# A change to a kernel

A Trainium2 kernel in raw Bass. Each change is traced through the code before it is run; then its result is given, and at the end why.

## The inputs

From the reference program:

~~~python
kernel_name = 'mk_gnn_preln_d4_gnn_r8_98f856'
~~~

The reference program's inputs, by name, type and shape:

~~~text
x: float32 [6250, 256]
src: int32 [100000]
dst: int32 [100000]
edge_type_11: int32 [100000]
L0_gnn_W_l: float32 [256, 256]
L0_gnn_W_r: float32 [256, 256]
L0_gnn_att: float32 [4, 64]
L0_gnn_bias: float32 [256]
L0_gnn_W1: float32 [256, 256]
L0_gnn_b1: float32 [256]
L0_gnn_W2: float32 [256, 256]
L0_gnn_b2: float32 [256]
L0_gnn_gamma1: float32 [256]
L0_gnn_beta1: float32 [256]
L0_gnn_gamma2: float32 [256]
L0_gnn_beta2: float32 [256]
L1_gnn_weight: float32 [256, 256]
L1_gnn_bias: float32 [256]
L1_gnn_alpha: float32 [11, 1]
L2_gnn_W1_msg: float32 [256, 256]
L2_gnn_b1_msg: float32 [256]
L2_gnn_W1_self: float32 [256, 256]
L2_gnn_b1_self: float32 [256]
L2_gnn_W2_msg: float32 [256, 256]
L2_gnn_b2_msg: float32 [256]
L2_gnn_W2_self: float32 [256, 256]
L2_gnn_b2_self: float32 [256]
L3_gnn_W_u: float32 [8, 256]
L3_gnn_b_u: float32 [8]
L3_gnn_W_v: float32 [8, 256]
~~~

## The kernel

This version passes the check below. Parts that the changes do not touch are left out, as marked.

~~~python
from contextlib import ExitStack
import numpy as np
import concourse.bass as bass
from concourse import mybir
F32 = mybir.dt.float32
I32 = mybir.dt.int32
BF16 = mybir.dt.bfloat16
ALU = mybir.AluOpType
ACT = mybir.ActivationFunctionType
AX = mybir.AxisListType
P = 128
N, D, E = (6250, 256, 100000)
NT = -(-N // P)
NP = NT * P
# ... lines 15 to 17 left out
PAIRS = ET // 2
NV = PAIRS + NT - 1
S = 2 * NV
SB = -(-S // P)
SP_ = SB * P
VP = SP_ // 2
VG = 4
NU = NV // VG
# ... lines 26 to 32 stand in the diff
RELS = 11
LN_EPS = BN_EPS = 1e-05
BIG = 1e+30
GT = 7
# ... lines 37 to 40 left out
class Count:
    def __init__(self, sem):
        self.sem, self.base = (sem, 0)
class U:
    def __init__(self, val, c):
        self.val, self.c = (val, c)
class Turn:
    def __init__(self, val, c, total, inside):
        self.val, self.c, self.total, self.inside = val, c, total, inside
    def has(self, lag):
        return self.inside or 0 <= self.c - lag < self.total
    def at(self, lag):
        return U(self.val - lag, self.c - lag)
def turns(eng, total, body, lag, steady=None, written_out=False):
# ... lines 55 to 70 left out
def build(nc, t, out):
    with ExitStack() as top:
        made = {}
        def own(name):
            made[name] = made.get(name, 0) + 1
            return name if made[name] == 1 else f'{name}_{made[name]}'
        def sb(name, shape, dt=F32, ctx=top):
            return ctx.enter_context(nc.sbuf_tensor(own(name), shape, dt))
        def bank(name, ctx):
            return ctx.enter_context(nc.psum_tensor(own(name), [P, 512], F32))
# ... lines 81 to 87 stand in the diff
        def part(region, at, shape):
            n = int(np.prod(shape))
            v = region[:, at:at + n]
            if len(shape) == 2:
                v = v.rearrange('p (a b) -> p a b', b=shape[1])
            elif len(shape) == 3:
                v = v.rearrange('p (a b c) -> p a b c', b=shape[1], c=shape[2])
            return v
        A256, B256, C256 = (tiles(A, D), tiles(B, D), tiles(C, D))
        ident = sb('ident', [P, P])
        iota = sb('iota', [P, P])
        gidx = sb('gidx', [P, ET], I32)
        rel = sb('rel', [P, S])
# ... lines 101 to 106 stand in the diff
        nmr = sb('nmr', [P, NT])
        deg = sb('deg', [P, NT])
# ... lines 109 to 111 left out
        def dram(name, shape, dt=F32):
            return nc.dram_tensor(name, shape, dt).ap()
        T0, T1, T2, T3 = (dram(f'table{i}', [NP, D]) for i in range(4))
# ... lines 115 to 119 left out
        et_d = dram('edge_tile_of_step', [P, SB])
        wgt_d = dram('weights_by_step', [P, S])
# ... lines 122 to 133 stand in the diff
        tr_full = [sem(f's_tr_full{b}') for b in (0, 1)]
        lhs_full = [sem(f's_lhs_full{b}') for b in (0, 1)]
        mid_full = [sem(f's_mid_full{b}') for b in (0, 1)]
# ... lines 137 to 143 stand in the diff
        slot_kept = [sem(f's_slot_kept{b}') for b in range(RING)]
        aux_full = [sem(f's_aux_full{b}') for b in (0, 1)]
        aux_free = [sem(f's_aux_free{b}') for b in (0, 1)]
        ping, pong, stats_done = (sem('s_ping'), sem('s_pong'), sem('s_stats'))
# ... lines 148 to 154 stand in the diff
        def of_visits(eng, table, v0, regs, top):
            eng.load(regs, table[0:1, bass.ds(v0, len(regs))])
            return [eng.snap(r, min_val=0, max_val=top) for r in regs]
        def registers(eng, name, n):
            name = own(f'r_{name}')
            return [eng.alloc_register(f'{name}_{k}') for k in range(n)]
        def at_tile(view, v):
            return view[:, bass.ds(v, 1), :].rearrange('p a c -> p (a c)')
# ... lines 163 to 173 left out
        with ExitStack() as ctx:
            pss = [bank(f'ps_m{i}', ctx) for i in range(2)]
            keys_i = part(A, 0, [ET]).bitcast(I32)
            keys = part(A, 800, [PAIRS])
# ... lines 178 to 197 left out
            with phase() as block:
# ... lines 199 to 249 left out
                def _(v):
# ... lines 251 to 268 left out
                    v.tensor_tensor(keys, keys, lane, ALU.add).then_inc(own_v, 1)
                    v.wait_ge(own_v, 1)
                    v.sem_inc(own_v, -1)
                    v.tensor_scalar(step_i, step_i, 1, None, ALU.logical_shift_right).then_inc(own_v, 1)
# ... lines 273 to 275 left out
                    v.wait_ge(own_v, 1)
# ... lines 277 to 282 stand in the diff
                        v.sem_inc(own_v, -1)
                    v.tensor_tensor(ntf, visit, pair, ALU.subtract)
                    v.tensor_scalar(pair, pair, float(PAIRS - 1), None, ALU.min).then_inc(own_v, 1)
# ... lines 286 to 305 left out
                    for c in range(SB):
# ... lines 307 to 311 left out
                        v.tensor_copy(visits[0:1, 1, c * 64:(c + 1) * 64], pss[1][0:1, 2 * P:3 * P].rearrange('p (k two) -> p k two', two=2)[:, :, 0]).then_inc(own_v, 1)
# ... lines 313 to 315 left out
                    v.tensor_scalar(visits[0:1, 4, :], visits[0:1, 1, :], 2 * RG0 - 1, None, ALU.bitwise_and)
# ... lines 317 to 323 stand in the diff
                    v.tensor_scalar(visits[0:1, 3, :], visits[0:1, 1, :], 1, None, ALU.logical_shift_right).then_inc(own_v, 1)
# ... lines 325 to 327 left out
                    v.wait_ge(hot_full[1], 1)
                    v.sem_inc(hot_full[1], -1)
# ... lines 330 to 367 left out
                def _(te):
# ... lines 369 to 387 left out
                        te.transpose(pss[0][:, 2 * P:3 * P], wrow[:, c, :], ident[:, :]).then_inc(tr_full[0], 1)
# ... lines 389 to 398 stand in the diff
                            v.bn_stats(st[:, bass.ds(u.val, 1), :].rearrange('p a c -> p (a c)'), at_tile(view, u.val))
# ... lines 400 to 431 left out
                    def _(a):
# ... lines 433 to 439 stand in the diff
                mb = sb('mid_bias', [P, 2], F32, ctx) if mid_bias else None
                hs = sb('src_tile', [P, 2, nsrc, D], F32, ctx)
# ... lines 442 to 444 left out
                psO = [bank(f'psO{b}', ctx) for b in (0, 1)]
                psM = [bank(f'psM{b}', ctx) for b in (0, 1)]
# ... lines 447 to 452 stand in the diff
                        sp.sem_inc(aux_full[0], 1)
                        sp.sem_inc(aux_full[1], 1)
                        if save:
                            for g in range(GT):
                                sp.wait_ge(s_add.sem, 2 + (g + 1) * GT + s_add.base)
                                for table, view in save:
                                    sp.dma_start(table[g * GT * P:(g + 1) * GT * P, :].rearrange('(t p) c -> p t c', p=P), view[:, g * GT:(g + 1) * GT, :]).then_inc(s_st.sem, 16)
                                    s_st.base += 16
                            sp.wait_ge(s_st.sem, s_st.base)
# ... lines 462 to 556 left out
                    def _(v):
# ... lines 558 to 579 left out
                        elif self_stages:
# ... lines 581 to 587 left out
                            for t_ in turns(v, NT, 8, 3):
# ... lines 589 to 593 left out
                                    total(t_.at(1))
# ... lines 595 to 601 stand in the diff
                        def _(g):
                            gpsimd(g, rows)
                s_add.base += NT + 2
        def ln_pre(view, keep=None):
            def pre(a, u, hs):
# ... lines 607 to 615 left out
        def segment_softmax(LG, logits, heads, room, peak=None, beside=None, by_step=False):
# ... lines 617 to 628 left out
            with ExitStack() as ctx:
                carry = sb('carry', [P, SB, 3, H], F32, ctx)
                dstrow = sb('dstrow', [P, SB, P], F32, ctx)
                ps = [bank(f'ps_s{b}', ctx) for b in (0, 1)]
# ... lines 633 to 637 left out
                        def _(sp):
                            if h0 == 0:
                                load(sp, dstrow[:, :, :], dst_d.rearrange('p (c e) -> p c e', e=P))
                                if by_step:
                                    load(sp, valid, step_d.rearrange('p (c e) -> p c e', e=P))
                                    load(sp, etcol, et_d, allow_slow_non_contiguous=True)
                                loaded(sp)
                                sp.sem_inc(aux_full[0], 1)
# ... lines 646 to 874 left out
                        def _(a):
                            if beside:
                                beside(a)
                            for h in range(H):
                                a.wait_ge(ping, 1)
                                a.sem_inc(ping, -1)
                                x = a.activation(RL[:, h], RL[:, h], ACT.Exp)
                            x.then_inc(hot_full[0], 1)
# ... lines 883 to 886 left out
        def rows_count(name, n=2):
            return [Count(sem(f's_rows_{name}{b}')) for b in range(n)]
        def add_visits(v, u, regs, acc, ps, width, nbank):
            nt = of_visits(v, node_of, u.val * VG, regs, NT - 1)
            for j in range(VG):
                v.wait_ge(step_full, 1)
                v.sem_inc(step_full, -1)
                v.wait_ge(s_add.sem, u.val * VG + (j + nbank) + s_add.base)
                dst_ = at_tile(acc, nt[j])
                v.tensor_tensor(dst_, dst_, ps[(u.c * VG + j) % nbank][:, 0:width], ALU.add).then_inc(s_add.sem, 1)
        def zero_acc(v, acc_flat, nbank):
            v.memset(acc_flat, 0.0).then_inc(own_v, 1)
            v.wait_ge(own_v, 1)
            v.sem_inc(own_v, -1)
# ... lines 901 to 908 stand in the diff
                if keep:
                    keep(u, b)
# ... lines 911 to 917 stand in the diff
                sp.sem_inc(ring_free[b], 1)
            for b in range(ring):
                sp.sem_inc(ring_free[b], 1)
# ... lines 921 to 928 left out
        def gather(g, table, rows_of, s_rows, ring, per, free, idx):
# ... lines 930 to 934 left out
            def fetch(u):
                at = u.c % ring * wide
                for half in (0, 1):
# ... lines 938 to 940 left out
                    for j in range(per):
                        column = at + half * per + j
                        g.indirect_dma_start(out=rows_of(b * per + j), out_offset=None, in_=table, in_offset=bass.IndirectOffsetOnAxis(ap=idx[:, column:column + 1], axis=0)).then_inc(s_rows[b].sem, 16)
            for t_ in turns(g, steps, ring, 1):
# ... lines 945 to 947 left out
                if t_.has(0):
# ... lines 949 to 963 stand in the diff
                if own:
# ... lines 965 to 970 left out
                def beside(u):
                    return u.c % 2 == 0 and (not isinstance(u.val, int) or u.val // 2 < NT)
                with phase() as block:
                    @block.sync
                    def _(sp):
# ... lines 976 to 980 left out
                        if own:
                            load(sp, W[:, :, :], kchunks(t[own[1]]))
                            load(sp, ownb[:, :], bcast_row(t[own[2]]))
                        if weighted or fold or own:
# ... lines 985 to 991 stand in the diff
                            b = u.c // 2 % 2
                            if beside(u):
                                a.wait_ge(src_free[b], 1)
                                a.sem_inc(src_free[b], -1)
                                a.dma_start(parts[:, b, 0:CHAINS, :], scat.rearrange('(k n) c -> n k c', k=CHAINS)[bass.ds(u.val * (P // 2), P), :, :]).then_inc(s_load[b].sem, 16)
                        def own_fill(u):
                            if beside(u):
                                a.activation(h_tile[:, :], at_tile(own[0], u.val // 2), ACT.Copy).then_inc(mid_full[0], 1)
                        def own_copyT(u):
                            if beside(u):
                                a.wait_ge(tr_full[0], 1)
                                a.sem_inc(tr_full[0], -1)
                                a.activation(hT[:, :, :].rearrange('p k n -> p (k n)'), psH[:, 0:2 * P], ACT.Copy).then_inc(lhs_full[0], 1)
# ... lines 1005 to 1010 left out
                        if fold:
                            for t_ in turns(a, 2 * NT, 4, 0, written_out=True):
# ... lines 1013 to 1034 stand in the diff
                                te.sem_inc(mid_full[0], -1)
                                for k in (0, 1):
                                    x = te.transpose(psH[:, k * P:(k + 1) * P], h_tile[:, k * P:(k + 1) * P], ident[:, :])
                                x.then_inc(tr_full[0], 1)
                        def own_mm(u):
                            if beside(u):
                                te.wait_ge(lhs_full[0], 1)
                                te.sem_inc(lhs_full[0], -1)
                                for k in (0, 1):
                                    x = te.matmul(psW[:, 0:D], hT[:, k, :], W[:, k, :], start=k == 0, stop=k == 1)
                                x.then_inc(res_full[0], 1)
# ... lines 1046 to 1055 stand in the diff
                                te.sem_inc(aux_full[1], -1)
                            for t_ in turns(te, NU, 2, 0, written_out=True):
                                multiply(t_.at(0))
# ... lines 1059 to 1068 stand in the diff
                        if fold:
                            s_add_start(v, NB)
# ... lines 1071 to 1077 stand in the diff
                            else:
                                for j in range(GS):
# ... lines 1080 to 1086 stand in the diff
                                v.sem_inc(res_full[0], -1)
                                v.tensor_tensor(at_tile(own[0], u.val // 2), psW[:, 0:D], ownb[:, :], ALU.add)
# ... lines 1089 to 1093 left out
                        def fold_add(u):
                            if beside(u):
# ... lines 1096 to 1102 stand in the diff
                                v.sem_inc(own_v, -1)
# ... lines 1104 to 1136 stand in the diff
            if fold:
                for b in (0, 1):
                    s_load[b].base += 16 * len(range(b, NT, 2))
        def attention_fetch0(LG, attc, room):
            G = part(room, 0, [RG0 * EG, D])
            rows_by = part(room, RG0 * EG * D, [2, GS * P // 2]).bitcast(BF16)
            spread = part(room, RG0 * EG * D + GS * P, [2, GS * P])
            s_rows = rows_count('att0_', RG0)
            s_keep = [Count(sem(f's_keep{b}')) for b in range(RG0)]
            s_row_in = [sem(f's_row_in{b}') for b in (0, 1)]
            row_free = [sem(f's_row_free{b}') for b in (0, 1)]
            with ExitStack() as ctx:
                idx = sb('gather_rows', [P, 2 * RG0 * EG], I32, ctx)
# ... lines 1150 to 1154 left out
                with phase() as block:
                    @block.sync
                    def _(sp):
                        sp.wait_ge(ping, 1)
                        sp.sem_inc(ping, -1)
                        for h in range(HEADS0):
                            load(sp, attc[h % 2 * 64:h % 2 * 64 + 64, h // 2, h:h + 1], t['L0_gnn_att'][h:h + 1, :].rearrange('a c -> c a'), allow_slow_non_contiguous=True)
                        loaded(sp)
                        sp.sem_inc(pong, 1)
                        def keep(u, b):
# ... lines 1165 to 1171 stand in the diff
                    @block.scalar
                    def _(a):
                        def rows_in(u):
# ... lines 1175 to 1179 left out
                            a.dma_start(rows_by[:, b, :], rrow_d[bass.ds(u.val * 2, GS), :].rearrange('(a q) e -> a (q e)', a=1).partition_broadcast(P).rearrange('p a e -> p (a e)')).then_inc(s_row_in[b], 16)
# ... lines 1181 to 1191 left out
                    def _(te):
                        regs = registers(te, 'nt_att0', VG)
                        def fetch_xr(u):
# ... lines 1195 to 1198 left out
                            nt = te.snap(regs[u.c % VG], min_val=0, max_val=NT - 1)
# ... lines 1200 to 1238 left out
                    def _(v):
# ... lines 1240 to 1251 left out
                        def hots(u):
                            if u.c % VG:
                                return
                            b = u.c // VG % 2
                            v.wait_ge(s_row_in[b], 16)
                            v.sem_inc(s_row_in[b], -16)
                            v.tensor_scalar(spread[:, b, :], rows_by[:, b, :], lane_no[:, 0:1], None, ALU.is_equal).then_inc(hot_ready[b], 1)
# ... lines 1259 to 1261 left out
                        def feats(u):
# ... lines 1263 to 1266 left out
                            slot = v.snap(slots[u.c % VG], min_val=0, max_val=2 * RG0 - 1)
                            group = v.snap(groups[u.c % VG], min_val=0, max_val=NEG)
# ... lines 1269 to 1295 left out
                        for b in (0, 1):
                            v.wait_ge(aux_free[b], 1)
                            v.sem_inc(aux_free[b], -1)
                            v.wait_ge(row_free[b], 1)
# ... lines 1300 to 1314 stand in the diff
                with phase() as block:
                    @block.sync
                    def _(sp):
                        pairs = registers(sp, f'pair_in_{name}', VG)
                        def back(u):
                            b = u.c % LB
                            pair = of_visits(sp, pair_of, u.val * VG, pairs, PAIRS - 1)
                            sp.wait_ge(back_free[b], 1)
# ... lines 1323 to 1350 left out
                    def _(te):
                        def multiply(u):
# ... lines 1353 to 1357 left out
                            for j in range(VG):
# ... lines 1359 to 1365 left out
                                x.then_inc(step_full, 1)
# ... lines 1367 to 1369 left out
                    def _(v):
                        regs = registers(v, f'nt_{name}', VG)
# ... lines 1372 to 1377 stand in the diff
                        for b in (0, 1):
                            v.sem_inc(slot_kept[b], 1)
                        zero_acc(v, acc_flat, NB)
                        def scale(u):
                            b, lb = (u.c % 2, u.c % LB)
                            pair = of_visits(v, pair_of, u.val * VG, pairs, PAIRS - 1)
                            v.wait_ge(s_back_in[lb], 16 * VG)
                            v.sem_inc(s_back_in[lb], -16 * VG)
# ... lines 1386 to 1412 left out
        def grp(view, u, n=GT):
            return view[:, bass.ds(u.val * n, n), :]
        def column_norm(Y, gamma, beta, finish, scale_, gb, beside=None):
# ... lines 1416 to 1423 left out
                    def _(sp):
                        load(sp, gb[:, 0, :], bcast_row(gamma))
                        load(sp, gb[:, 1, :], bcast_row(beta))
                        if beside:
                            beside(sp)
                        sp.wait_ge(s_in.sem, s_in.base)
                        sp.sem_inc(aux_full[0], 1)
                    @block.gpsimd
                    def _(g):
                        g.memset(ones[:, 0, :], 1.0).then_inc(own_p, 1)
                        g.wait_ge(own_p, 1)
                        g.sem_inc(own_p, -1)
                        g.affine_select(out=ones[:, 1, :], in_=ones[:, 0, :], compare_op=ALU.is_ge, fill=0.0, base=TAIL - 1, pattern=[[0, P]], channel_multiplier=-1).then_inc(own_p, 1)
                        g.wait_ge(own_p, 1)
                        g.sem_inc(own_p, -1)
                        g.sem_inc(hot_full[0], 1)
# ... lines 1440 to 1535 left out
        def scatter_pass(SUP, room, table):
            Q = 4
            NQ = S // Q
            RB = 4
# ... lines 1540 to 1553 left out
                earlier = sb('earlier', [P, 2, Q], F32, ctx)
                idx = sb('idx', [P, RB, Q], I32, ctx)
# ... lines 1556 to 1725 left out
        def attention_fetch3(LG, SV, rows_room, T_room):
# ... lines 1727 to 1738 left out
            with ExitStack() as ctx:
                idx = sb('gather_rows', [P, 2 * R3 * GS], I32, ctx)
                psS = [bank(f'psS{b}', ctx) for b in (0, 1)]
                with phase() as block:
# ... lines 1743 to 1767 left out
                    def _(g):
                        gather(g, T4, lambda k: G[:, k, :], s_rows, R3, GS, free3, idx)
                    @block.scalar
                    def _(a):
                        def rows_in(u):
                            b = u.c % 2
                            a.wait_ge(row_free[b], 1)
                            a.sem_inc(row_free[b], -1)
                            a.dma_start(rows_by[:, b, :], rrow_d[bass.ds(u.val * GS, GS), :].rearrange('(a q) e -> a (q e)', a=1).partition_broadcast(P).rearrange('p a e -> p (a e)')).then_inc(s_row_in[b], 16)
                        for t_ in turns(a, NU, 2, 0, written_out=True):
                            rows_in(t_.at(0))
# ... lines 1779 to 1794 left out
                    def _(v):
# ... lines 1796 to 1802 left out
                        def hots(u):
                            b = u.c % 2
                            v.wait_ge(s_row_in[b], 16)
                            v.sem_inc(s_row_in[b], -16)
                            v.tensor_scalar(spread[:, b, :], rows_by[:, b, :], lane_no[:, 0:1], None, ALU.is_equal).then_inc(hot_full[b], 1)
# ... lines 1808 to 1833 left out
                        steady = (NU - first) // R3 * R3
# ... lines 1835 to 1889 left out
        with ExitStack() as L0:
            LG = sb('logits0', [P, SP_, HEADS0], F32, L0)
            attc = sb('att_cols', [P, 2, HEADS0], F32, L0)
# ... lines 1893 to 1901 stand in the diff
                with phase() as block:
                    @block.sync
                    def _(sp):
                        def group(u):
                            sp.wait_ge(src_free[0], 1)
                            sp.sem_inc(src_free[0], -1)
                            sp.dma_start(xl[:, :, :], T0[bass.ds(u.val * (GT * P), GT * P), :].rearrange('(t p) c -> p t c', p=P)).then_inc(s_load[0].sem, 16)
                        for t_ in turns(sp, GT, GT, 0):
                            group(t_.at(0))
                        sp.wait_ge(s_zero.sem, s_zero.base)
# ... lines 1912 to 1923 left out
                    def _(v):
                        v.sem_inc(src_free[0], 1)
# ... lines 1926 to 1931 stand in the diff
                            v.tensor_scalar(x2[:, :, 0:1], hit, -1.0, BIG, ALU.add, ALU.mult).then_inc(own_v, 1)
# ... lines 1933 to 2019 left out
        dense_loop(1, D, w_ffn, copy_pre, post_ffn, mid_bias=True, nrows=1, prepare=(norm_mult, norm_shift))
# ... lines 2021 to 2034 left out
        def post_support(v, u, ps, rows):
# ... lines 2036 to 2043 stand in the diff
                def norm(u):
                    x = a.activation(at_tile(A256, u.val), at_tile(B256, u.val), ACT.Relu, bias=nmr[:, bass.ds(u.val, 1)], scale=rstd[:, bass.ds(u.val, 1)])
                    if u.c % GT == GT - 1:
                        x.then_inc(res_full[0], 1)
                for t_ in turns(a, NT, GT, 0):
                    norm(t_.at(0))
            @block.sync
            def _(sp):
                for g in range(GT):
                    sp.wait_ge(res_full[0], 1)
                    sp.sem_inc(res_full[0], -1)
# ... lines 2055 to 2063 stand in the diff
                load(sp, rows[:, 0, :], bcast_row(t[f'L2_gnn_b{k}_msg']))
# ... lines 2065 to 2076 stand in the diff
            v.scalar_tensor_tensor(out=y, in0=rows[:, 0, :], scalar=dg, in1=y, op0=ALU.mult, op1=ALU.add).then_inc(own_v, 1)
# ... lines 2078 to 2095 stand in the diff
            LG3 = sb('logits3', [P, SP_, HEADS3], F32, L3)
            SV = sb('dst_scores', [P, NT, HEADS3], F32, L3)
# ... lines 2098 to 2104 left out
            def post_uv(v, u, ps, rows):
                v.tensor_tensor(H4[:, bass.ds(u.val, 1), D:WT].rearrange('p a c -> p (a c)'), ps[:, 0:HEADS3], rows[:, 0, 0:HEADS3], ALU.add)
                return v.tensor_copy(at_tile(SV, u.val), ps[:, HEADS3:2 * HEADS3])
            dense_loop(1, 2 * HEADS3, w_uv, pre_uv, post_uv, nrows=1, save=[(T4, H4)])
# ... lines 2109 to 2115 stand in the diff
                    @block.vector
                    def _(v):
                        def final(u):
                            acc = ACC3[:, bass.ds(u.val * GT, GT), :]
                            v.tensor_scalar(rd[:, :, :], acc[:, :, D:WT], 0.5, None, ALU.max).then_inc(own_v, 1)
# ... lines 2121 to 2175 left out
~~~

## The check

Each version is built for the chip and then run in the instruction-level simulator with its race detector on. The run must end, and the outputs must be finite and agree with the reference within bounds. A version can fail by a data race, a semaphore race, a deadlock, NaN or inf, wrong values, a read of memory that it has not written, or a refusal by the build. The simulator fills memory that was never written with NaN and refuses most reads of bytes that still belong to an earlier tile.

## Change 1, to the kernel above

~~~diff
--- before.py
+++ after.py
@@ -26,7 +26,7 @@
 GS = 2 * VG
 EG = 4
 NEG = ET // EG
-RG, RG0 = (6, 8)
+RG, RG0 = (12, 8)
 EROWS = ET - (SB - 1) * P
 HEADS0, HEADS3 = (4, 8)
 WT = D + HEADS3
@@ -81,7 +81,7 @@
         def sem(name):
             return top.enter_context(nc.semaphore(name))
         A = sb('regionA', [P, NT * 264])
-        B = sb('regionB', [P, NT * 265])
+        B = sb('regionB', [P, NT * 266])
         C = sb('regionC', [P, NT * 264])
         def tiles(region, width, cols=None):
             return region[:, 0:NT * width].rearrange('p (t c) -> p t c', c=width)
@@ -101,6 +101,7 @@
         visits = sb('visits', [1, 5, VP], I32)
         node_of, pair_of, slot_of, group_of, slot0_of = (visits[0:1, k, :] for k in range(5))
         visits_by = sb('visits_by_group', [1, NEG], I32)
+        units_by = sb('units_by_group', [1, NEG], I32)
         lane_no = sb('lane_no', [P, 1])
         eps = sb('eps', [P, 1])
         rstd = sb('rstd', [P, NT])
@@ -122,12 +123,14 @@
         srccol_d = dram('sources_by_step', [P, S])
         Eb = dram('edge_rows', [PAIRS, P, 2 * D])
         scat = dram('scatter_sums', [CHAINS * ND, D])
+        x_d = dram('x_kept', [NP, D])
         s_in = Count(sem('s_in'))
         s_meta = sem('s_meta')
         s_tiles = sem('s_tiles')
         s_st = Count(sem('s_st'))
         s_back = Count(sem('s_back'))
         s_zero = Count(sem('s_zero'))
+        s_x = [sem(f's_x{g}') for g in range(GT)]
         own_v, own_a, own_p = (sem(f's_own_{k}') for k in 'vap')
         src_full = [sem(f's_src_full{b}') for b in (0, 1)]
         src_free = [sem(f's_src_free{b}') for b in (0, 1)]
@@ -137,7 +140,7 @@
         act_full = [sem(f's_act_full{b}') for b in (0, 1)]
         res_full = [sem(f's_res_full{b}') for b in (0, 1)]
         res_free = [sem(f's_res_free{b}') for b in (0, 1)]
-        hot_full = [sem(f's_hot_full{b}') for b in (0, 1)]
+        hot_full = [sem(f's_hot_full{b}') for b in range(4)]
         hot_free = [sem(f's_hot_free{b}') for b in (0, 1)]
         idx_full = [sem(f's_idx_full{b}') for b in range(RING)]
         slot_free = [sem(f's_slot_free{b}') for b in range(RING)]
@@ -148,7 +151,8 @@
         step_full = sem('s_step_full')
         s_landed = Count(sem('s_landed'))
         s_used = Count(sem('s_used'))
-        ring_free = [sem(f's_ring_free{b}') for b in range(RG0)]
+        s_units = Count(sem('s_units'))
+        ring_free = [sem(f's_ring_free{b}') for b in range(RG)]
         hot_ready = [sem(f's_hot_ready{b}') for b in (0, 1)]
         s_add = Count(sem('s_add'))
         s_load = [Count(sem(f's_load{b}')) for b in (0, 1)]
@@ -277,6 +281,10 @@
                     v.sem_inc(own_v, -1)
                     v.scalar_tensor_tensor(out=odd, in0=visit, scalar=-2.0, in1=stepno, op0=ALU.mult, op1=ALU.add)
                     v.tensor_scalar(visits_by[0:1, :], keys[0:1, :].rearrange('p (g two) -> p g two', two=2)[:, :, 1], 1.0, None, ALU.add)
+                    v.tensor_scalar(units_by[0:1, :], keys[0:1, :].rearrange('p (g two) -> p g two', two=2)[:, :, 1], float(VG), None, ALU.add).then_inc(own_v, 1)
+                    v.wait_ge(own_v, 1)
+                    v.sem_inc(own_v, -1)
+                    v.tensor_scalar(units_by[0:1, :], units_by[0:1, :], 2, None, ALU.logical_shift_right)
                     for c in range(SB):
                         v.tensor_scalar(below, keys, visit[:, c:c + 1], 0.0, ALU.is_lt, ALU.add, accum_out=pair[:, c:c + 1]).then_inc(own_v, 1)
                         v.wait_ge(own_v, 1)
@@ -317,7 +325,7 @@
                     v.tensor_scalar(visits[0:1, 2, :], visits[0:1, 1, :], 171.0, None, ALU.mult).then_inc(own_v, 1)
                     v.wait_ge(own_v, 1)
                     v.sem_inc(own_v, -1)
-                    v.tensor_scalar(visits[0:1, 2, :], visits[0:1, 2, :], 11, None, ALU.logical_shift_right).then_inc(own_v, 1)
+                    v.tensor_scalar(visits[0:1, 2, :], visits[0:1, 2, :], 12, None, ALU.logical_shift_right).then_inc(own_v, 1)
                     v.wait_ge(own_v, 1)
                     v.sem_inc(own_v, -1)
                     v.scalar_tensor_tensor(out=visits[0:1, 2, :], in0=visits[0:1, 2, :], scalar=float(-2 * RG), in1=visits[0:1, 1, :], op0=ALU.mult, op1=ALU.add)
@@ -389,10 +397,14 @@
                     te.wait_ge(res_free[0], 1)
                     te.sem_inc(res_free[0], -1)
             s_in.base = base_in + 32
-        def ln_stats(view):
+        def ln_stats(view, beside=None):
             with ExitStack() as ctx:
                 st = sb('ln_parts', [P, NT, 6], F32, ctx)
                 with phase() as block:
+                    if beside:
+                        @block.sync
+                        def _(sp):
+                            beside(sp)
                     @block.vector
                     def _(v):
                         def stats(u):
@@ -433,7 +445,7 @@
                         a.wait_ge(ping, 1)
                         a.sem_inc(ping, -1)
                         a.activation(rstd[:, :], rstd[:, :], ACT.Sqrt, bias=eps[:, 0:1]).then_inc(pong, 1)
-        def dense_loop(nsrc, ncols, wload, pre, post, mid_bias=False, nrows=0, save=None, beside=None, self_stages=(), gpsimd=None, prepare=None):
+        def dense_loop(nsrc, ncols, wload, pre, post, mid_bias=False, nrows=0, save=None, beside=None, self_stages=(), gpsimd=None, prepare=None, first_in=None):
             with ExitStack() as ctx:
                 W = sb('weights', [P, max(2 * nsrc, 4 if mid_bias else 2), ncols], F32, ctx)
                 rows = sb('bias_rows', [P, nrows, D], F32, ctx) if nrows else None
@@ -447,6 +459,8 @@
                 with phase() as block:
                     @block.sync
                     def _(sp):
+                        if first_in:
+                            first_in(sp)
                         wload(sp, W, rows, mb)
                         sp.wait_ge(s_in.sem, s_in.base)
                         sp.sem_inc(src_full[0], 1)
@@ -595,7 +609,7 @@
                                 if t_.has(3):
                                     logit(t_.at(3))
                         else:
-                            for t_ in turns(v, NT, 8, 0):
+                            for t_ in turns(v, NT, 8, 0, written_out=first_in is not None):
                                 use(t_.at(0))
                     if gpsimd:
                         @block.gpsimd
@@ -901,8 +915,7 @@
             s_add_start(v, nbank)
         def s_add_start(v, nbank):
             v.sem_inc(s_add.sem, nbank)
-        def landed_groups(sp, s_rows, used, unused, ring, keep=None, kept=None):
-            behind = ring // 2
+        def landed_groups(sp, s_rows, used, unused, ring, behind, by, top, keep=None, kept=None):
             def group(u):
                 b = u.c % ring
                 sp.wait_ge(s_rows[b].sem, (u.val - b) // ring * (16 * EG) + 16 * EG + s_rows[b].base)
@@ -911,7 +924,7 @@
                 sp.sem_inc(s_landed.sem, 1)
             def release(u):
                 b = u.c % ring
-                done = sp.value_load(visits_by[0:1, bass.ds(u.val, 1)], min_val=1, max_val=NV)
+                done = sp.value_load(by[0:1, bass.ds(u.val, 1)], min_val=1, max_val=top)
                 if kept:
                     kept(u, b)
                 sp.wait_ge(used.sem, done + (used.base + unused))
@@ -949,15 +962,17 @@
                     bring(t_.at(0))
                 if t_.has(1):
                     fetch(t_.at(1))
-        def plain_pass(name, table, acc, acc_flat, width, weighted, fold=None, own=None):
-            NB = 4
-            s_rows = rows_count(name, RG)
+        plain_rows = rows_count('plain', RG)
+        def plain_pass(name, table, room, acc, acc_flat, weighted, fold=None, own=None):
+            NB, HB, LATE = (12, 4, 3)
+            s_rows = plain_rows
             with ExitStack() as ctx:
-                G = sb('rows_in', [P, RG * EG, width], F32, ctx)
+                G = part(room, 0, [RG * EG, D])
                 idx = sb('gather_rows', [P, 2 * RG * EG], I32, ctx)
-                hot = sb('hot', [P, 2, GS, P], F32, ctx)
+                hot = sb('hot', [P, HB, GS, P], F32, ctx)
                 wgt = sb('step_weights', [P, S], F32, ctx) if weighted else None
-                ps = [bank(f'ps_p{i}', ctx) for i in range(NB)]
+                banks = [bank(f'ps_p{i}', ctx) for i in range(NB // 2)]
+                ps = [banks[i // 2][:, i % 2 * D:(i % 2 + 1) * D] for i in range(NB)]
                 if fold:
                     parts = part(fold[1], 0, [2, CHAINS + 1, D])
                     total = part(fold[1], 2 * (CHAINS + 1) * D, [D])
@@ -985,7 +1000,7 @@
                             loaded(sp)
                             sp.sem_inc(aux_full[0], 1)
                             sp.sem_inc(aux_full[1], 1)
-                        landed_groups(sp, s_rows, s_add, NB, RG)
+                        landed_groups(sp, s_rows, s_units, 0, RG, RG - 2, units_by, NU)
                     @block.scalar
                     def _(a):
                         def sums_in(u):
@@ -1013,22 +1028,22 @@
                                 sums_in(t_.at(0))
                     @block.gpsimd
                     def _(g):
-                        gather(g, table, lambda k: G[:, k, 0:D], s_rows, RG, EG, ring_free, idx)
+                        gather(g, table, lambda k: G[:, k, :], s_rows, RG, EG, ring_free, idx)
                     @block.tensor
                     def _(te):
-                        slots, groups = registers(te, f'slot_{name}', VG), registers(te, f'group_{name}', VG)
+                        slots, groups = registers(te, f'slot_{name}', VG), registers(te, f'group_{name}', 1)
                         def multiply(u):
-                            b = u.c % 2
+                            b = u.c % HB
                             slot = of_visits(te, slot_of, u.val * VG, slots, 2 * RG - 1)
-                            group = of_visits(te, group_of, u.val * VG, groups, NEG)
+                            last_group, = of_visits(te, group_of, u.val * VG + (VG - 1), groups, NEG)
                             te.wait_ge(hot_full[b], 1)
                             te.sem_inc(hot_full[b], -1)
+                            te.wait_ge(s_add.sem, (u.val + 1) * VG + s_add.base)
+                            te.wait_ge(s_landed.sem, (last_group & 255) + s_landed.base)
                             for j in range(VG):
-                                te.wait_ge(s_landed.sem, (group[j] & 255) + s_landed.base)
-                                te.wait_ge(s_add.sem, u.val * VG + (j + 1) + s_add.base)
                                 for k in (0, 1):
-                                    x = te.matmul(ps[(u.c * VG + j) % NB][:, 0:width], hot[:, b, 2 * j + k, :], at_tile(G, slot[j] * 2 + k), start=k == 0, stop=k == 1)
-                                x.then_inc(step_full, 1)
+                                    x = te.matmul(ps[(u.c * VG + j) % NB], hot[:, b, 2 * j + k, :], at_tile(G, slot[j] * 2 + k), start=k == 0, stop=k == 1)
+                            x.then_inc(s_units.sem, 1)
                         def own_trans(u):
                             if beside(u):
                                 te.wait_ge(mid_full[0], 1)
@@ -1046,10 +1061,12 @@
                         if own:
                             te.wait_ge(aux_full[1], 1)
                             te.sem_inc(aux_full[1], -1)
-                            for t_ in turns(te, NU, 2, 0, steady=2 * (NT - 1), written_out=True):
-                                own_trans(t_.at(0))
-                                multiply(t_.at(0))
-                                own_mm(t_.at(0))
+                            for t_ in turns(te, NU, 4, 1, steady=2 * (NT - 1), written_out=True):
+                                if t_.has(1):
+                                    multiply(t_.at(1))
+                                    own_mm(t_.at(1))
+                                if t_.has(0):
+                                    own_trans(t_.at(0))
                         else:
                             if weighted:
                                 te.wait_ge(aux_full[1], 1)
@@ -1059,10 +1076,6 @@
                     @block.vector
                     def _(v):
                         regs = registers(v, f'nt_{name}', VG)
-                        if width > D:
-                            v.memset(G[:, :, D:width], 1.0).then_inc(own_v, 1)
-                            v.wait_ge(own_v, 1)
-                            v.sem_inc(own_v, -1)
                         if weighted or fold or own:
                             v.wait_ge(aux_full[0], 1)
                             v.sem_inc(aux_full[0], -1)
@@ -1071,7 +1084,7 @@
                         else:
                             zero_acc(v, acc_flat, NB)
                         def hots(u):
-                            b = u.c % 2
+                            b = u.c % HB
                             if weighted:
                                 for j in range(GS):
                                     x = weighted_one_hot(v, hot[:, b, j, :], u.val * GS + j, wgt)
@@ -1080,7 +1093,12 @@
                                     x = one_hot(v, hot[:, b, j, :], u.val * GS + j)
                             x.then_inc(hot_full[b], 1)
                         def adds(u):
-                            add_visits(v, u, regs, acc, ps, width, NB)
+                            nt = of_visits(v, node_of, u.val * VG, regs, NT - 1)
+                            v.wait_ge(s_units.sem, u.val + 1 + s_units.base)
+                            for j in range(VG):
+                                v.wait_ge(s_add.sem, u.val * VG + (j + NB) + s_add.base)
+                                x = at_tile(acc, nt[j])
+                                v.tensor_tensor(x, x, ps[(u.c * VG + j) % NB], ALU.add).then_inc(s_add.sem, 1)
                         def own_out(u):
                             if beside(u):
                                 v.wait_ge(res_full[0], 1)
@@ -1096,7 +1114,7 @@
                                 v.wait_ge(own_v, 1)
                                 v.sem_inc(own_v, -1)
                                 v.sem_inc(src_free[u.c // 2 % 2], 1)
-                                v.wait_ge(s_add.sem, u.val * VG + NB + s_add.base)
+                                v.wait_ge(s_add.sem, max(0, u.val + 1 - LATE) * VG + NB + s_add.base)
                                 x = at_tile(acc, u.val // 2)
                                 v.tensor_tensor(x, x, total, ALU.add).then_inc(own_v, 1)
                                 v.wait_ge(own_v, 1)
@@ -1104,33 +1122,28 @@
                         if fold:
                             for b in (0, 1):
                                 v.sem_inc(src_free[b], 1)
-                            for t_ in turns(v, NU, 4, 1, steady=2 * (NT - 1), written_out=True):
+                            for t_ in turns(v, NU, 4, LATE, steady=2 * (NT - 1), written_out=True):
                                 if t_.has(0):
                                     hots(t_.at(0))
                                 if t_.has(0):
                                     fold_sum(t_.at(0))
-                                if t_.has(1):
-                                    adds(t_.at(1))
+                                if t_.has(LATE):
+                                    adds(t_.at(LATE))
                                 if t_.has(0):
                                     fold_add(t_.at(0))
                             for b in (0, 1):
                                 v.wait_ge(src_free[b], 1)
                                 v.sem_inc(src_free[b], -1)
                         elif own:
-                            for t_ in turns(v, NU, 2, 1, steady=2 * (NT - 1), written_out=True):
+                            for t_ in turns(v, NU, 4, LATE, steady=2 * (NT - 1), written_out=True):
                                 if t_.has(0):
                                     hots(t_.at(0))
-                                if t_.has(1):
-                                    adds(t_.at(1))
-                                if t_.has(1):
-                                    own_out(t_.at(1))
-                        else:
-                            for t_ in turns(v, NU, 2, 1, written_out=True):
-                                if t_.has(0):
-                                    hots(t_.at(0))
-                                if t_.has(1):
-                                    adds(t_.at(1))
+                                if t_.has(2):
+                                    own_out(t_.at(2))
+                                if t_.has(LATE):
+                                    adds(t_.at(LATE))
             s_add.base += NV + NB
+            s_units.base += NU
             s_landed.base += NEG
             for b in range(RG):
                 s_rows[b].base += 16 * EG * len(range(b, NEG, RG))
@@ -1165,7 +1178,7 @@
                             sp.dma_start(Eb[bass.ds(u.val * 2, 2), :, :].rearrange('a p c -> p a c'), G[:, b * EG:(b + 1) * EG, :].rearrange('p (a k) c -> p a (k c)', k=2)).then_inc(s_keep[b].sem, 16)
                         def kept(u, b):
                             sp.wait_ge(s_keep[b].sem, (u.val - b) // RG0 * 16 + 16 + s_keep[b].base)
-                        landed_groups(sp, s_rows, s_used, 0, RG0, keep, kept)
+                        landed_groups(sp, s_rows, s_used, 0, RG0, RG0 // 2, visits_by, NV, keep, kept)
                     @block.gpsimd
                     def _(g):
                         gather(g, T0, lambda k: G[:, k, :], s_rows, RG0, EG, ring_free, idx)
@@ -1300,15 +1313,15 @@
                             v.sem_inc(row_free[b], -1)
             s_landed.base += NEG
             s_used.base += NV
-        def attention_sum(name, LG, heads, head_major, extras, acc, acc_flat, room):
+        LB = 3
+        s_back_in = [sem(f's_back_in{b}') for b in range(LB)]
+        back_free = [sem(f's_back_free{b}') for b in range(LB)]
+        def attention_sum(name, LG, heads, head_major, extras, count, acc, acc_flat, room):
             NB = 4
-            width = D + heads + sum((k for _, k in extras))
-            LB = 3
+            width = D + heads + sum((k for _, k in extras)) + count
             GL = part(room, 0, [LB, VG, 2 * D])
             Gs = part(room, LB * GS * D, [2 * GS, width])
             hot = part(room, LB * GS * D + 2 * GS * width, [2, GS, P])
-            s_back_in = [sem(f's_back_in_{name}{b}') for b in range(LB)]
-            back_free = [sem(f's_back_free_{name}{b}') for b in range(LB)]
             with ExitStack() as ctx:
                 minus = sb('minus_rel', [P, S], F32, ctx)
                 ps = [bank(f'ps_p{i}', ctx) for i in range(NB)]
@@ -1372,6 +1385,10 @@
                         pairs = registers(v, f'pair_{name}', VG)
                         for b in range(LB):
                             v.sem_inc(back_free[b], 1)
+                        if count:
+                            v.memset(Gs[:, :, width - 1:width], 1.0).then_inc(own_v, 1)
+                            v.wait_ge(own_v, 1)
+                            v.sem_inc(own_v, -1)
                         v.tensor_scalar(minus[:, :], rel[:, :], -1.0, None, ALU.mult).then_inc(own_v, 1)
                         v.wait_ge(own_v, 1)
                         v.sem_inc(own_v, -1)
@@ -1893,9 +1910,9 @@
             attention_fetch0(LG, attc, B)
             PK = sb('peaks_last', [P, SP_, HEADS0 + 1], F32, L0)
             segment_softmax(LG, LG[:, :, :], HEADS0, (A, B), peak=PK, by_step=True, beside=lambda a: zero_sums(a, range(3, CHAINS)))
-            WB = D + 2 * HEADS0 + 1
+            WB = D + 2 * HEADS0 + 2
             ACCB = tiles(B, WB)
-            attention_sum('a0', LG, HEADS0, True, [(PK, HEADS0 + 1)], ACCB, B[:, 0:NT * WB], A)
+            attention_sum('a0', LG, HEADS0, True, [(PK, HEADS0 + 1)], 1, ACCB, B[:, 0:NT * WB], A)
             with ExitStack() as ctx:
                 xl = part(A, 0, [GT, D])
                 sm = [sb(f'small{k}', [P, GT, HEADS0], F32, ctx) for k in range(4)]
@@ -1926,6 +1943,7 @@
                         def join(u):
                             acc = ACCB[:, bass.ds(u.val * GT, GT), :]
                             wsum, peak, hit = (acc[:, :, D:D + 4], acc[:, :, D + 4:D + 8], acc[:, :, D + 8:D + 9])
+                            v.tensor_copy(deg[:, bass.ds(u.val * GT, GT)], acc[:, :, D + 9])
                             e, s_, x2, x3 = (k[:, :, :] for k in sm)
                             sl = SL[:, bass.ds(u.val * GT, GT), :]
                             bw = [P, GT, HEADS0]
@@ -2036,8 +2054,15 @@
             return v.tensor_copy(at_tile(A256, u.val), ps[:, 0:D])
         dense_loop(1, D, w_one('L1_gnn_weight'), ln_pre(B256), post_support)
         scatter_pass(A256, C, T1)
-        plain_pass('l1', T1, B256, None, D, True, fold=(t['L1_gnn_bias'], A))
-        ln_stats(B256)
+        plain_pass('l1', T1, C, B256, None, True, fold=(t['L1_gnn_bias'], A))
+        def put_away(sp):
+            for g in range(GT):
+                sp.dma_start(x_d[g * GT * P:(g + 1) * GT * P, :].rearrange('(t p) c -> p t c', p=P), B256[:, g * GT:(g + 1) * GT, :]).then_inc(s_st.sem, 16)
+                s_st.base += 16
+        def bring_back(sp):
+            for g in range(GT):
+                sp.dma_start(B256[:, g * GT:(g + 1) * GT, :], x_d[g * GT * P:(g + 1) * GT * P, :].rearrange('(t p) c -> p t c', p=P)).then_inc(s_x[g], 16)
+        ln_stats(B256, put_away)
         with phase() as block:
             @block.scalar
             def _(a):
@@ -2055,9 +2080,7 @@
                     sp.dma_start(T2[g * GT * P:(g + 1) * GT * P, :].rearrange('(t p) c -> p t c', p=P), A256[:, g * GT:(g + 1) * GT, :]).then_inc(s_st.sem, 16)
                     s_st.base += 16
                 sp.wait_ge(s_st.sem, s_st.base)
-        WC = D + 1
-        ACC1 = tiles(C, WC)
-        plain_pass('l2a', T2, ACC1, C[:, 0:NT * WC], WC, False, own=(A256, 'L2_gnn_W1_self', 'L2_gnn_b1_self'))
+        plain_pass('l2a', T2, B, C256, C[:, 0:NT * D], False, own=(A256, 'L2_gnn_W1_self', 'L2_gnn_b1_self'))
         def conv_weights(k):
             def w(sp, W, rows, mb):
                 load(sp, W[:, 0:2, :], kchunks(t[f'L2_gnn_W{k}_msg']))
@@ -2065,12 +2088,11 @@
             return w
         def sums_pre(acc):
             def pre(a, u, hs):
-                return a.activation(hs[:, 0, :], acc[:, bass.ds(u.val, 1), 0:D].rearrange('p a c -> p (a c)'), ACT.Copy)
+                return a.activation(hs[:, 0, :], at_tile(acc, u.val), ACT.Copy)
             return pre
         def post_conv1(v, u, ps, rows):
             y = at_tile(A256, u.val)
-            dg = ACC1[:, bass.ds(u.val, 1), D:D + 1].rearrange('p a c -> p (a c)')
-            v.tensor_copy(deg[:, bass.ds(u.val, 1)], dg)
+            dg = deg[:, bass.ds(u.val, 1)]
             v.tensor_tensor(y, y, ps[:, 0:D], ALU.add).then_inc(own_v, 1)
             v.wait_ge(own_v, 1)
             v.sem_inc(own_v, -1)
@@ -2078,18 +2100,20 @@
             v.wait_ge(own_v, 1)
             v.sem_inc(own_v, -1)
             return v.scalar_tensor_tensor(out=y, in0=y, scalar=0.1, in1=y, op0=ALU.mult, op1=ALU.max)
-        dense_loop(1, D, conv_weights(1), sums_pre(ACC1), post_conv1, nrows=1, save=[(T3, A256)])
-        plain_pass('l2b', T3, C256, C[:, 0:NT * D], D, False, own=(A256, 'L2_gnn_W2_self', 'L2_gnn_b2_self'))
+        dense_loop(1, D, conv_weights(1), sums_pre(C256), post_conv1, nrows=1, save=[(T3, A256)])
+        plain_pass('l2b', T3, B, C256, C[:, 0:NT * D], False, own=(A256, 'L2_gnn_W2_self', 'L2_gnn_b2_self'))
         def post_conv2(v, u, ps, rows):
-            x = at_tile(B256, u.val)
-            v.tensor_tensor(x, x, at_tile(A256, u.val), ALU.add).then_inc(own_v, 1)
+            x, y = at_tile(B256, u.val), at_tile(A256, u.val)
+            v.scalar_tensor_tensor(out=y, in0=rows[:, 0, :], scalar=deg[:, bass.ds(u.val, 1)], in1=y, op0=ALU.mult, op1=ALU.add).then_inc(own_v, 1)
             v.wait_ge(own_v, 1)
             v.sem_inc(own_v, -1)
-            v.scalar_tensor_tensor(out=x, in0=rows[:, 0, :], scalar=deg[:, bass.ds(u.val, 1)], in1=x, op0=ALU.mult, op1=ALU.add).then_inc(own_v, 1)
+            v.tensor_tensor(y, y, ps[:, 0:D], ALU.add).then_inc(own_v, 1)
             v.wait_ge(own_v, 1)
             v.sem_inc(own_v, -1)
-            return v.tensor_tensor(x, x, ps[:, 0:D], ALU.add)
-        dense_loop(1, D, conv_weights(2), sums_pre(C256), post_conv2, nrows=1)
+            if u.val % GT == 0:
+                v.wait_ge(s_x[u.val // GT], 16)
+            return v.tensor_tensor(x, x, y, ALU.add)
+        dense_loop(1, D, conv_weights(2), sums_pre(C256), post_conv2, nrows=1, first_in=bring_back)
         ln_stats(B256)
         H4 = tiles(A, WT)
         with ExitStack() as L3:
@@ -2109,7 +2133,7 @@
             attention_fetch3(LG3, SV, C, A)
             segment_softmax(LG3, LG3[:, :, :], HEADS3, (A, C))
             ACC3 = tiles(C, WT)
-            attention_sum('a3', LG3, HEADS3, False, [], ACC3, C[:, 0:NT * WT], A)
+            attention_sum('a3', LG3, HEADS3, False, [], 0, ACC3, C[:, 0:NT * WT], A)
             with ExitStack() as ctx:
                 rd = sb('denominators', [P, GT, HEADS3], F32, ctx)
                 with phase() as block:
~~~

### Trace

1. Hunks in order.
- RG 6→12, region B 265→266 columns per tile; new `units_by`, `x_d`, `s_x`, `s_units`; `hot_full` 2→4; `ring_free` RG0→RG.
- Setup: `units_by` computed; shift 11→12 for the slot.
- `ln_stats` gets a sync body; `dense_loop` gets `first_in` and `written_out`.
- `landed_groups`: `behind`, `by`, `top` become parameters.
- `plain_pass`: G moves into a region, NB 4→12 half banks, HB=4, LATE=3, one increment per unit, new lags on tensor and vector.
- `attention_fetch0`: explicit arguments.
- `attention_sum`: shared `s_back_in`/`back_free`, a count column in Gs.
- `join` writes `deg`; B is stored to `x_d` and brought back; `post_conv1`/`post_conv2` change.

2. Sizes. NT=49. E=100000 gives 782 edge tiles; the line for ET is left out, and 784 fits its divisions: PAIRS=392, NV=440, NU=110, NEG=196. The slot is pair − 24·((171·pair)>>12). Since 171·24=4104, the quotient is exact while the pair is below 512; 391 passes. Slots are 0..23, and `slot*2+k` reaches 47 of 48 columns. G takes 48·256=12288 columns: C has 12936, B has 13034. It fits.

3. `units_by`: `visits_by` is key+1, so the unit count is ceil((key+1)/4)=(key+4)>>2. Key 439 gives 110=NU. The add increments `own_v`, is waited for and cleared before the in-place shift, so the shift reads finished data. Closed.

4. Ring of 12. Can `release` hang? release(g) follows group(g+10). The unit that finishes group g spans at most four pairs, so it needs about g+2 groups landed. Gathering g+10 needs release(g−2), which is earlier. No cycle. Whether `gather` indexes a list of length RING by `ring` is left out.

5. PSUM halves. Six banks make twelve 256-column halves, and unit u uses banks 2(u%3) and the next. multiply(u) waits `s_add >= 4(u+1)`, with `s_add` started at 12, so visits through 4u−9 are added: unit u−3 complete. `adds(u)` waits `s_units >= u+1`, after the unit's last matmul, and the Trainium skill's TensorE page says matmuls complete in program order. The second half's `start` clears bits for the bank but not data, after the first half's group has ended. No collision. With `psH` and `psW` as banks, eight are used.

6. Does a loop body of 4 agree with a ring of three units? Only if `written_out=True` means full unrolling; `turns` is left out. `s_x[u.val // GT]` and `max(0, u.val + 1 - LATE)` also want integers, so the new lines consistently assume it. The verdict does not rest on this.

7. `hot`, four buffers. hots(4) rewrites buffer 0 at vector turn 4; adds(0) at turn 3 waited `s_units >= 1`, so multiply(0) had finished. In general hots(t) follows adds(t−4). Closed.

8. Fold: at turn t, `fold_add` waits for (t−2)·4+12, which is adds through unit t−3, just issued. At t=0 the wait is 12, the start value. Closed.

9. Own path, scalar side. own_copyT(2) rewrites hT after `tr_full` from own_trans(2), which tensor issues after own_mm(0). psH is rewritten by own_trans(2) after own_mm(0) waited `lhs_full` from own_copyT(0). Both are ordered.

10. Own path, psW: a single buffer. own_mm writes `psW[:, 0:D]` and increments `res_full[0]`; own_out waits for it, subtracts 1, and reads psW with no increment of its own. What keeps own_mm(u) behind own_out(u−2)?
- Before: multiply(u) waited for 4u+4 with a start of 4, so all adds of unit u−1 were done, and those sit behind own_out(u−2) on the vector queue. For u=2, eight real adds were required.
- After, u=4: tensor turn 5 runs multiply(4), waiting for 20, eight real adds, so unit 1 is added. Vector turn 4 runs hots(4), own_out(2), adds(1). own_out(2) is before adds(1). Ordered.
- u=96: unit 93 must be added; vector turn 96 issues own_out(94) and then adds(93). Ordered.
- u=2: tensor turn 3 runs multiply(2), waiting for 3·4=12. The start value is already 12. No add is required.

11. Other paths to own_mm(2), looking for one after own_out(0). `hot_full[2]` comes from hots(2), which vector turn 2 issues before own_out(0). `s_landed` comes from sync, whose releases follow `s_units` from tensor. `lhs_full` comes from own_copyT(2), which waits on `tr_full`, from own_trans(2), from `mid_full`, from own_fill(2). The printed bodies have no wait on vector. Vector turn 2 has no adds, as LATE=3. So nothing orders the psW read of own_out(0) before the `start` matmul of own_mm(2). Its increment of `res_full[0]` is likewise unordered with the `sem_inc(res_full[0], -1)` of own_out(0).

12. How close is it in time? After own_mm(0), tensor still runs multiply(1), own_trans(2) and multiply(2), sixteen multiplying matmuls, while vector needs one addition. The value is probably right; the fault is the missing order. The Trainium skill's PSUM page says a bank must be semaphore-guarded between engines.

13. Remaining places. `attention_sum` in A: 6144+16·266+2048=12448 of 12936. WB=266 matches region B, and D+9 is the count column set by the memset under an `own_v` wait. The one-hot must be unweighted for it to be the degree; those lines are left out. `back_free` now serves two calls; its final draining is left out, though similar local semaphores are drained.

14. `x_d`: put_away adds to `s_st.base`, and the norm phase waits the whole base before l2a gathers into B. bring_back starts after the l2b phase, and each group's first use waits for its own `s_x[g]`. `post_conv2` places an `own_v` wait between dependent updates of y. Closed.

15. Weighing: the first fault met is in pass l2a, between own_out(0) and own_mm(2) on psW, present on every schedule as an unordered pair. The `res_full` increment is its companion, but lands only when that matmul completes, after the data access. The forecast is a data race on PSUM; the doubt is whether the detector judges by ordering or by actual overlap, plus the left-out scalar loop.

Verdict before the run: it fails with a data race (chance of passing: 33 in 100).

### Result

The version failed with a data race.

~~~text
PsumBankConflict: PSUM bank conflict (core 0): PE WRITE(ps_own) and the earlier DVE READ(ps_own) both use PSUM bank 7, partitions 0-31, and nothing orders them: the earlier instruction is DVE instruction #7584 and engine PE is only synchronized with DVE instructions through #7583.
Prior Instruction I-69243 : DVE TensorTensor out=[dt.float32@regionA_set:[[12936, 128], [1, 256]]] in=[dt.float32@ps_own_set:[[512, 128], [1, 256]], dt.float32@own_bias_set:[[256, 128], [1, 256]]] op=AluOpType.add 
Current Instruction I-58987 :  PE Matmult out=[dt.float32@ps_own_set:[[512, 128], [1, 256]]] in=[dt.float32@own_weights_set:[[512, 128], [1, 256]], dt.float32@own_T_set:[[256, 128], [1, 128]]] start_tensor_calc=True stop_tensor_calc=False tile_size=(128, 128) tile_position=(0, 0) 
~~~

## Trying a fix

Steps 10 and 11 found this. DVE #7584 is own_out(0), reading `ps_own` (psW) in bank 7; the PE Matmult is own_mm(2), synchronized only through #7583. A repair must make own_mm(u) wait on vector work issued after own_out(u−2); adds(u−2) is such work, already counted by `s_add`.

~~~diff
--- before.py
+++ after.py
@@ -1054,4 +1054,5 @@
                         def own_mm(u):
                             if beside(u):
+                                te.wait_ge(s_add.sem, (u.val - 1) * VG + NB + s_add.base)
                                 te.wait_ge(lhs_full[0], 1)
                                 te.sem_inc(lhs_full[0], -1)
~~~

own_mm(2) now waits for 16, which adds(0) supplies at vector turn 3, after own_out(0) at turn 2. Data read and `res_full` decrement both precede it. At u=0 the wait is 8, below the start of 12. At u=96, adds(94) at turn 97 needs only multiply(94), so no cycle arises. No semaphore total or space changes. The remaining risk is a later fault in left-out code or the new `x_d` path. Chance of passing: 76 in 100.

The patched version passed the check.

The run confirms that the added wait orders the pair (not run on a chip). It cures the fault but over-orders: from u=4 `multiply(u)` already suffices, and `own_mm(u)` loses overlap with `adds(u-2)`; `multiply(u+1)` needs the same count anyway. "A repair must" is too strong: an increment on `own_out(u-2)` itself, with a wait for it in `own_mm(u)`, would do. "needs only multiply(94)" is false: `adds(94)` also follows `hots(97)` on the vector queue.

## Why change 1 failed

The deciding rule is the check's, that two engines on one PSUM bank need an order between them; the Trainium skill's PSUM page asks for the same semaphore guard. Before the change the start value was 4, so `multiply(2)`'s wait of 12 needed eight adds, the last four of which, `adds(1)`, were queued behind `own_out(0)`. On a chip an overlap would be a collision, but eight matmuls stand between, so actual harm is unclear.

The trace in hindsight. The forecast was right, by the right cause: step 10 found the wait of 12 already met, and step 11 closed the other paths. Step 12 is false in "vector needs one addition": before `own_out(0)` the vector queue must also finish `hots(2)`, which builds eight one-hots. `multiply(2)` waits for that same `hots(2)`, so the guaranteed margin is its own 8 matmuls, not sixteen. The result settles the doubt whether the detector judges by order. Step 6 rests on the left-out `turns`, step 4 partly on left-out `gather` lines. Step 15 is false where it counts the `res_full` increment as a companion fault. Step 11 is right that the increment of `own_mm(2)` is unordered with the decrement, but it is ordered after the increment of `own_mm(0)`, which the wait in `own_out(0)` counted, so it is safe without the patch.

To carry over. When a change deepens a ring and raises its semaphore's start value, recheck each other buffer that relied on that semaphore, above all in the first trips, where the raised start value already meets the wait.
